# Rescheduling the end of the attention phase and the start of the FFN: last rotary chunk, output-projection order, PE warm-up products and second-layernorm hand-offs

A Trainium2 kernel in raw Bass, reviewed for correctness before it was run.

## The reference

~~~python
import numpy as np
import jax
import jax.numpy as jnp
def _softmax(x, axis=-1):
    return jax.nn.softmax(x, axis=axis)
def _gelu(x):
    return jax.nn.gelu(x, approximate=True)
def _silu(x):
    return jax.nn.silu(x)
def _sigmoid(x):
    return jax.nn.sigmoid(x)
def _layernorm(x, axis=-1, eps=1e-05):
    m = jnp.mean(x, axis=axis, keepdims=True)
    v = jnp.var(x, axis=axis, keepdims=True)
    return (x - m) / jnp.sqrt(v + eps)
def _scatter_add(tgt, idx, src, axis=0):
    return tgt.at[idx].add(src)
def _segment_sum(src, seg, n):
    return jax.ops.segment_sum(src, seg, n)
kernel_name = 'mk_seq_preln_d1_jaxref_r8_e4fd31'
def setup_inputs(seed: int=0):
    np.random.seed(seed)
    _w = jnp.asarray
    def _L0_attn_setup():
        import jax, jax.numpy as jnp
        import numpy as np
        HIDDEN = 256
        NUM_HEADS = 16
        HEAD_DIM = 128
        WINDOW = 128
        ROPE_THETA = 10000.0
        B, L = (1, 512)
        def _apply_rotary(x, cos, sin):
            d2 = x.shape[-1] // 2
            x1, x2 = (x[..., :d2], x[..., d2:])
            return jnp.concatenate([x1 * cos - x2 * sin, x2 * cos + x1 * sin], axis=-1)
        key = jax.random.key(seed)
        k0, k1, k2, k3, k4 = jax.random.split(key, 5)
        s = 1.0 / np.sqrt(HIDDEN)
        return {'hidden_states': jax.random.normal(k0, (B, L, HIDDEN), dtype=jnp.float32), 'wq': jax.random.normal(k1, (HIDDEN, NUM_HEADS * HEAD_DIM), dtype=jnp.float32) * s, 'wk': jax.random.normal(k2, (HIDDEN, NUM_HEADS * HEAD_DIM), dtype=jnp.float32) * s, 'wv': jax.random.normal(k3, (HIDDEN, NUM_HEADS * HEAD_DIM), dtype=jnp.float32) * s, 'wo': jax.random.normal(k4, (NUM_HEADS * HEAD_DIM, HIDDEN), dtype=jnp.float32) * s}
    _L0_attn_in = _L0_attn_setup()
    def _L0_ffn_setup():
        import jax, jax.numpy as jnp
        import numpy as np
        EPS = 1e-08
        def _bit_quant(w):
            scale = jnp.maximum(jnp.mean(jnp.abs(w)), EPS)
            w_ternary = jnp.clip(jnp.round(w / scale), -1.0, 1.0)
            return w + jax.lax.stop_gradient(w_ternary - w)
        key = jax.random.key(seed)
        k = jax.random.split(key, 5)
        emb, dff = (256, 1024)
        B, S = (4, 256)
        x = jax.random.normal(k[0], (B, S, emb), dtype=jnp.float32)
        w1 = jax.random.normal(k[1], (dff, emb), dtype=jnp.float32) * 0.02
        b1 = jax.random.normal(k[2], (dff,), dtype=jnp.float32) * 0.02
        w2 = jax.random.normal(k[3], (emb, dff), dtype=jnp.float32) * 0.02
        b2 = jax.random.normal(k[4], (emb,), dtype=jnp.float32) * 0.02
        return {'x': x, 'w1': w1, 'b1': b1, 'w2': w2, 'b2': b2}
    _L0_ffn_in = _L0_ffn_setup()
    _d = {'L0_attn_hidden_states': _L0_attn_in['hidden_states'], 'L0_attn_wq': _L0_attn_in['wq'], 'L0_attn_wk': _L0_attn_in['wk'], 'L0_attn_wv': _L0_attn_in['wv'], 'L0_attn_wo': _L0_attn_in['wo'], 'L0_ffn_w1': _L0_ffn_in['w1'], 'L0_ffn_b1': _L0_ffn_in['b1'], 'L0_ffn_w2': _L0_ffn_in['w2'], 'L0_ffn_b2': _L0_ffn_in['b2']}
    _x0 = _d['L0_attn_hidden_states']
    _d['L0_attn_hidden_states'] = jax.random.normal(jax.random.fold_in(jax.random.key(seed), 1), (1, 1024, 256), dtype=_x0.dtype)
    del _x0
    return _d
def reference(L0_attn_hidden_states, L0_attn_wq, L0_attn_wk, L0_attn_wv, L0_attn_wo, L0_ffn_w1, L0_ffn_b1, L0_ffn_w2, L0_ffn_b2):
    def _L0_attn_ref(hidden_states, wq, wk, wv, wo):
        import jax, jax.numpy as jnp
        import numpy as np
        HIDDEN = 256
        NUM_HEADS = 16
        HEAD_DIM = 128
        WINDOW = 128
        ROPE_THETA = 10000.0
        B, L = (1, 512)
        def _apply_rotary(x, cos, sin):
            d2 = x.shape[-1] // 2
            x1, x2 = (x[..., :d2], x[..., d2:])
            return jnp.concatenate([x1 * cos - x2 * sin, x2 * cos + x1 * sin], axis=-1)
        Bsz, Ln, _ = hidden_states.shape
        dtype = hidden_states.dtype
        scale = HEAD_DIM ** (-0.5)
        def split_heads(x):
            return x.reshape(Bsz, Ln, NUM_HEADS, HEAD_DIM).transpose(0, 2, 1, 3)
        q = split_heads(hidden_states @ wq)
        k = split_heads(hidden_states @ wk)
        v = split_heads(hidden_states @ wv)
        inv_freq = 1.0 / ROPE_THETA ** (jnp.arange(0, HEAD_DIM, 2, dtype=jnp.float32) / HEAD_DIM)
        pos = jnp.arange(Ln, dtype=jnp.float32)
        freqs = pos[:, None] * inv_freq[None, :]
        cos = jnp.cos(freqs).astype(dtype)
        sin = jnp.sin(freqs).astype(dtype)
        q = _apply_rotary(q, cos, sin)
        k = _apply_rotary(k, cos, sin)
        q_pos = jnp.arange(Ln)[:, None]
        k_pos = jnp.arange(Ln)[None, :]
        valid = (k_pos > q_pos - WINDOW) & (k_pos <= q_pos)
        neg = jnp.finfo(dtype).min
        attn = jnp.einsum('bhqd,bhkd->bhqk', q, k) * scale
        attn = jnp.where(valid, attn, neg)
        attn = jax.nn.softmax(attn, axis=-1)
        out = jnp.einsum('bhqk,bhkd->bhqd', attn, v)
        out = out.transpose(0, 2, 1, 3).reshape(Bsz, Ln, NUM_HEADS * HEAD_DIM)
        return out @ wo
    def _L0_ffn_ref(x, w1, b1, w2, b2):
        import jax, jax.numpy as jnp
        import numpy as np
        EPS = 1e-08
        def _bit_quant(w):
            scale = jnp.maximum(jnp.mean(jnp.abs(w)), EPS)
            w_ternary = jnp.clip(jnp.round(w / scale), -1.0, 1.0)
            return w + jax.lax.stop_gradient(w_ternary - w)
        w1q = _bit_quant(w1)
        w2q = _bit_quant(w2)
        h = jnp.einsum('bsd,fd->bsf', x, w1q) + b1
        h = jax.nn.gelu(h, approximate=False)
        return jnp.einsum('bsf,df->bsd', h, w2q) + b2
    x = L0_attn_hidden_states
    x = x + _L0_attn_ref(_layernorm(x, axis=-1), L0_attn_wq, L0_attn_wk, L0_attn_wv, L0_attn_wo)
    x = x + _L0_ffn_ref(_layernorm(x, axis=-1), L0_ffn_w1, L0_ffn_b1, L0_ffn_w2, L0_ffn_b2)
    return x
_drawn_inputs = setup_inputs
def setup_inputs(seed=0):
    import zlib
    import numpy as np
    out = dict(_drawn_inputs(seed))
    spreads = {}
    factors = {'L0_ffn_b1': 42.62, 'L0_ffn_b2': 64.0}
    for name, (base, spread) in spreads.items():
        noise = np.random.default_rng([zlib.crc32(name.encode()), seed]).standard_normal(out[name].shape)
        drawn = base * np.exp(spread * noise) if base else spread * noise
        out[name] = jnp.asarray(drawn.astype(out[name].dtype))
    for name, factor in factors.items():
        out[name] = (out[name] * factor).astype(out[name].dtype)
    return out
~~~

## The kernel before

This version passed the check below.

Parts that the change does not touch are left out, as marked.

~~~python
from contextlib import ExitStack
import concourse.bass as bass
from concourse import mybir
P = 128
ALU = mybir.AluOpType
ACT = mybir.ActivationFunctionType
AX = mybir.AxisListType
F32 = mybir.dt.float32
F32R = mybir.dt.float32r
BIG = 3.4028234663852886e38
def preln_block_kernel(nc, x, wq, wk, wv, wo, w1t, b1, w2t, b2, cos_t, sin_t, in_prev, mask_t, ident, out):
    T, D = x.shape
    HD = P
    HEADS = wq.shape[1] // HD
    PAIRS = HEADS // 2
    NT = T // P
    KD = D // P
    F = w1t.shape[1]
    NF = F // P
    HALF = T // 2
    SCALE = float(HD) ** -0.5
    EPS_LN = 1e-5
    EPS_Q = 1e-8
    NW = D * F
    CHUNKS = 4 * HEADS
    LAST = 8 * PAIRS - 1
    assert T == 1024 and D == 256 and F == 1024
    with ExitStack() as ctx:
        def sb(name, shape, dt=F32):
            return ctx.enter_context(nc.sbuf_tensor(name, shape, dt))
        def bank(name):
            return ctx.enter_context(nc.psum_tensor(name, [P, 512], F32))
        def sem(name):
            return ctx.enter_context(nc.semaphore(name))
# ... lines 35 to 90 left out
        PR = [bank(f"PR{i}") for i in range(2)]
        SC = [bank(f"SC{i}") for i in range(2)]
        PT = bank("PT")
        OT = bank("OT")
        VO = [bank(f"VO{i}") for i in range(2)]
# ... lines 96 to 163 left out
        def hi_by(k):
            return (1, k // 4 + 1) if k % 4 == 3 else (0, k - k // 4 + 1)
        def lo_by(k):
            return k % 2, k // 2 + 1
        LAST_STEPS = 5
        block = ctx.enter_context(nc.Block())
        @block.sync
        def _(sp):
# ... lines 172 to 180 left out
            def load_o(pair):
                s = wo[bass.ds(pair * 2 * HD, 2 * HD), :].rearrange("(a p) n -> p a n", p=P)
                sp.dma_start(o_raw[:], s).then_inc(o_in, 16)
            def load_tables(half):
                hs = slice(half * HALF, (half + 1) * HALF)
                sp.dma_start(cos_sb[:, hs], cos_t[:, hs]).then_inc(tab_in[half], 16)
                sp.dma_start(sin_sb[:, hs], sin_t[:, hs]).then_inc(tab_in[half], 16)
            def swap(m, c):
                sp.wait_ge(proj_copied, m + 1)
                for to, fr in ((0, HD // 2), (HD // 2, 0)):
                    sp.dma_start(swapped[c][to:to + HD // 2, :],
                                 turn[c][fr:fr + HD // 2, :]).then_inc(swap_in[c], 16)
            def pair_steps(pair, ahead, first=False):
                for s in range(8):
                    if not (ahead == 0 and s >= 4):
                        swap(8 * pair + s + 4, s % 4)
                    if first and s in (1, 2):
                        sp.wait_ge(rot_done, 2)
                        h = NF // 2
                        fs = slice((s - 1) * h, s * h)
# ... lines 201 to 240 left out
            sp.dma_start(b2_sb[:], b2.rearrange("(a d) -> a d", a=1).broadcast_to([P, D])).then_inc(bias_in, 16)
            pair_steps(0, 2, True)
            with sp.Fori(1, PAIRS - 2) as pair:
                pair_steps(pair, 2)
            pair_steps(PAIRS - 2, 1)
            pair_steps(PAIRS - 1, 0)
            for c in range(NT // 2):
                sp.wait_ge(fin_done, c + 1)
                sp.dma_start(ov[:, 2 * c:2 * c + 2], final[:, 2 * c:2 * c + 2]).then_inc(out_done, 16)
            sp.wait_ge(out_done, 16 * (NT // 2))
        @block.tensor
        def _(pe):
            mm = nc.tensor.matmul
            def transpose_x(ln, half):
                banks = (SC, PR)[ln]
                if ln == 1 and half == 0:
                    pe.wait_ge(mean_read, 2)
                if half == 1:
                    pe.wait_ge(xt_lo_done, ln * 4 + 2)
                for t in range(4):
                    pe.wait_ge(xn_ready, ln * NT + half * 4 + t + 1)
                    for kd in range(KD):
                        tr = nc.tensor.transpose(banks[kd][:, t * P:(t + 1) * P],
                                                 xnorm[:, half * 4 + t, kd * P:(kd + 1) * P], ident_sb[:])
                        if t == 3:
                            tr.then_inc(xt_ready, 1)
            def warm_up(products):
                for _ in range(products):
                    mm(VO[0][:, 0:P], mean_ones[:], mean_ones[:], start=True, stop=True)
            def project(head, a, c, m):
                if c == 0:
                    pe.wait_ge(qklo_done, head + 1)
                if not (isinstance(m, int) and m < 2):
                    pe.wait_ge(proj_copied, m - 1)
                n = 0
                for kd in range(KD):
                    for wt, xt in ((qk_lo[a], xT_hi), (qk_hi[a], xT_lo), (qk_hi[a], xT_hi)):
                        last = mm(PR[c % 2][:], wt[:, c % 2, kd], xt[:, kd, half_of(c)],
                                  start=(n == 0), stop=(n == 3 * KD - 1))
                        n += 1
                last.then_inc(proj_done, 1)
            def project_v(pair, c, v):
                if c == 0:
                    pe.wait_ge(vlo_done, pair + 1)
# ... lines 285 to 288 left out
                for i in range(2):
                    t = 2 * c + i
                    n = 0
                    for kd in range(KD):
                        for xt, wt in ((xT_hi, v_lo), (xT_lo, v_hi), (xT_hi, v_hi)):
                            last = mm(VO[c % 2][:, i * 256:(i + 1) * 256], xt[:, kd, t * P:(t + 1) * P], wt[:, kd],
                                      start=(n == 0), stop=(n == 3 * KD - 1))
                            n += 1
                last.then_inc(v_done, 1)
            def scores(n, head, a, j):
# ... lines 299 to 304 left out
                for i in range(2):
# ... lines 306 to 309 left out
                    for p_, (q, k) in enumerate(terms):
                        last = mm(SC[j % 2][:, o0:(i + 1) * 256], q[:, t * P:(t + 1) * P], k[:, k0 * P:(t + 1) * P],
                                  start=(p_ == 0), stop=(p_ == 2))
                last.then_inc(scores_done, 1)
            def transpose_probs(n, j):
# ... lines 315 to 319 left out
                last.then_inc(pt_done, 1)
            def weigh_v(n, pair, a, j):
                pe.wait_ge(pt_masked, n + 1)
                pe.wait_ge(v_copied, 4 * pair + j + 1)
                if not (isinstance(n, int) and n == 0):
                    pe.wait_ge(otlo_done, n)
                for i in range(2):
                    t = 2 * j + i
                    b0 = 1 if t == 0 else 0
                    for b in range(b0, 2):
                        last = mm(OT[:, i * P:(i + 1) * P], v_sb[:, t - 1 + b, a * HD:(a + 1) * HD],
                                  probsT[:, i, b], start=(b == b0), stop=(b == 1))
                last.then_inc(pv_done, 1)
            def project_out(pair, c, w, last_pair=False):
                if c == 0:
                    pe.wait_ge(olo_done, pair + 1)
# ... lines 336 to 340 left out
                for i in range(2):
                    t = 2 * c + i
                    n = 0
                    for a in range(2):
                        for ot, wt in ((oT_hi(a), o_lo), (oT_lo(a), o_hi), (oT_hi(a), o_hi)):
                            last = mm(VO[c % 2][:, i * 256:(i + 1) * 256], ot[:, t * P:(t + 1) * P], wt[:, a],
                                      start=(n == 0), stop=(n == 5))
                            n += 1
                last.then_inc(wo_done, 1)
            def means_of_abs(n):
                pe.wait_ge(abs_done, 8)
                pe.wait_ge(proj_copied, n + 3)
                mm(PR[0][:, 0:8], mean_ones[:], abs_sum[:].rearrange("p k i -> p (k i)"),
                   start=True, stop=True).then_inc(mean_done, 1)
            def pair_steps(pair, first, last):
                for s in range(LAST_STEPS if last else 8):
                    n = 8 * pair + s
                    a, j = s // 4, s % 4
                    pa, pj = before(s)
                    if not (first and s == 0):
                        transpose_probs(n - 1, pj)
                    if not (last and s >= 4):
                        project(2 * pair + a + 1, 1 - a, j, n + 4)
                    if 1 <= s <= 4 and not first:
                        project_out(pair - 1, s - 1, 4 * pair - 5 + s)
                    if first and s < 2:
                        project_v(0, s + 2, s + 2)
                    if s == 0 and not first:
                        project_v(pair, 3, 4 * pair + 3)
                    if s >= 5 and not last:
                        project_v(pair + 1, s - 5, 4 * pair + s - 1)
                    if s % 2 == 0:
                        scores(n + 1, 2 * pair + (s + 1) // 4, (s + 1) // 4 % 2, (s + 1) % 4)
                    if not (first and s == 0):
                        weigh_v(n - 1, pair if s > 0 else pair - 1, pa, pj)
                    if s % 2 == 1:
                        scores(n + 1, 2 * pair + (s + 1) // 4, (s + 1) // 4 % 2, (s + 1) % 4)
                    if s == 3 and last:
                        means_of_abs(n)
            pe.wait_ge(consts_set, 1)
            warm_up(14)
            pe.wait_ge(ident_in, 16)
            transpose_x(0, 0)
            warm_up(7)
            pe.wait_ge(xt_lo_done, 2)
            project(0, 0, 0, 0)
            project(0, 0, 1, 1)
            transpose_x(0, 1)
            project_v(0, 0, 0)
            pe.wait_ge(xt_lo_done, 4)
            project(0, 0, 2, 2)
            project(0, 0, 3, 3)
            project_v(0, 1, 1)
            scores(0, 0, 0, 0)
            pair_steps(0, True, False)
            with pe.Fori(1, PAIRS - 1) as pair:
                pair_steps(pair, False, False)
            pair_steps(PAIRS - 1, False, True)
            transpose_probs(LAST - 3, 0)
            scores(LAST - 1, 2 * PAIRS - 1, 1, 2)
            weigh_v(LAST - 3, PAIRS - 1, 1, 0)
            scores(LAST, 2 * PAIRS - 1, 1, 3)
            transpose_probs(LAST - 2, 1)
            project_out(PAIRS - 1, 0, 4 * PAIRS - 4, True)
            weigh_v(LAST - 2, PAIRS - 1, 1, 1)
            transpose_probs(LAST - 1, 2)
            weigh_v(LAST - 1, PAIRS - 1, 1, 2)
            transpose_probs(LAST, 3)
            project_out(PAIRS - 1, 1, 4 * PAIRS - 3, True)
            weigh_v(LAST, PAIRS - 1, 1, 3)
            project_out(PAIRS - 1, 2, 4 * PAIRS - 2, True)
            transpose_x(1, 0)
            project_out(PAIRS - 1, 3, 4 * PAIRS - 1)
            hb = [SC[0], SC[1], VO[0], VO[1]]
            for half in range(2):
                pe.wait_ge(xt_lo_done, 4 + 2 * half + 2)
                for f in range(NF):
                    k = half * NF + f
                    if k in (0, NF // 2):
                        pe.wait_ge(tern_done[0 if k == 0 else 2], 1)
                    if k in (2, 3):
                        pe.wait_ge(wo_added, 4 * PAIRS - 3 + k)
                    if k >= 4:
                        pe.wait_ge(gelu_done, k - 3)
                    for kd in range(KD):
                        for p_, xt in enumerate((xT_lo, xT_hi)):
                            last = mm(hb[k % 4][:], w1_sb[:, kd, f * P:(f + 1) * P],
                                      xt[:, kd, half * HALF:(half + 1) * HALF],
                                      start=(kd == 0 and p_ == 0), stop=(kd == KD - 1 and p_ == 1))
                    last.then_inc(h_done, 1)
                    if k == 5:
                        transpose_x(1, 1)
            yb = [OT, PT, PR[0], PR[1]]
            pe.wait_ge(tern_done[1], 1)
            for c in range(NT // 2):
                pe.wait_ge(glo_done[0], (c // 2 + 1) * NF // 2)
                pe.wait_ge(glo_done[1], (c // 2 + 1) * NF // 2)
                for i in range(2):
                    t = 2 * c + i
                    for f in range(NF):
                        for p_, gt in enumerate((gT_lo, gT_hi)):
                            last = mm(yb[c][:, i * 256:(i + 1) * 256], gt[:, f, t * P:(t + 1) * P], w2_sb[:, f],
                                      start=(f == 0 and p_ == 0), stop=(f == NF - 1 and p_ == 1))
                last.then_inc(y_done, 1)
        @block.scalar
        def _(act):
            copy = nc.scalar.copy
            def xt_hi(ln, half):
                banks = (SC, PR)[ln]
                for kd in range(KD):
                    act.wait_ge(xt_ready, ln * 4 + half * 2 + kd + 1)
                    copy(xT_hi[:, kd, half * HALF:(half + 1) * HALF], banks[kd][:]).then_inc(xt_hi_done, 1)
            def qkhi(a, loads, head, reused):
                act.wait_ge(qk_in[a], 32 * loads)
# ... lines 455 to 467 left out
            def copy_proj(c, m):
                act.wait_ge(proj_done, m + 1)
                if not (isinstance(m, int) and m < 4):
                    act.wait_ge(rotlo_done, m - 3)
                copy(turn[c][:], PR[c % 2][:]).then_inc(proj_copied, 1)
            def rothi(a, c, m):
                act.wait_ge(rot_done, m + 1)
                copy(rot_hi(a, c % 2)[:, half_of(c)], turn[c][:]).then_inc(rothi_done, 1)
            def exps(n, j):
                act.wait_ge(negmax_done, n + 1)
# ... lines 478 to 487 left out
            def copy_v(c, v):
                act.wait_ge(v_done, v + 1)
                copy(v_sb[:, 2 * c:2 * c + 2], VO[c % 2][:].rearrange("p (t n) -> p t n", t=2)).then_inc(v_copied, 1)
            def ot_hi(n, a, j):
                act.wait_ge(pv_done, n + 1)
                copy(oT_hi(a)[:, 2 * j * P:(2 * j + 2) * P], OT[:, 0:256]).then_inc(othi_done, 1)
            def abs_sums(k, i):
# ... lines 495 to 498 left out
                nc.scalar.activation(dest[:, cs], raw[:, cs], ACT.Abs,
                                     accum_out=abs_sum[:, k, i:i + 1]).then_inc(abs_done, 1)
            def pair_steps(pair, first, last):
                for s in range(LAST_STEPS if last else 8):
                    n = 8 * pair + s
                    m = n + 4
                    a, j = s // 4, s % 4
                    if not (first and s == 0):
                        a2, c2 = before(s + 4, 2)
                        rothi(a2, c2, m - 2)
                    exps(n, j)
                    if first and s == 0:
                        scale_probs(n, j)
                        rothi(0, 2, 2)
                    if not (last and s >= 4):
                        copy_proj(j, m)
                    if not (first and s == 0):
                        scale_probs(n, j)
                        ot_hi(n - 1, *before(s))
                    if s == 0 and not first:
                        copy_v(2, 4 * pair + 2)
                    if s == 1 and not first:
                        copy_v(3, 4 * pair + 3)
                    if s < 2 and first:
                        copy_v(s + 2, s + 2)
                    if s >= 6 and not last:
                        copy_v(s - 6, 4 * pair + s - 2)
                    if s == 1 and not last:
                        qkhi(0, pair + 2, 2 * pair + 2, True)
                    if s == 5 and not last:
                        qkhi(1, pair + 2, 2 * pair + 3, True)
                    if s == 3 and not last:
                        vhi(pair + 1, True)
                    if s == (4 if last else 6):
                        ohi(pair, not first)
                    if first:
                        abs_sums(s // 4, s % 4)
            nc.scalar.preload_act_table(ACT.Exp)
            qkhi(0, 1, 0, False)
            vhi(0, False)
            xt_hi(0, 0)
            qkhi(1, 1, 1, False)
            copy_proj(0, 0)
            copy_proj(1, 1)
# ... lines 543 to 548 left out
            copy_v(1, 1)
            pair_steps(0, True, False)
            with act.Fori(1, PAIRS - 1) as pair:
                pair_steps(pair, False, False)
            pair_steps(PAIRS - 1, False, True)
            rothi(1, 3, CHUNKS - 1)
            exps(LAST - 2, 1)
# ... lines 556 to 565 left out
            xt_hi(1, 0)
            act.wait_ge(bias_in, 32)
            hb = [SC[0], SC[1], VO[0], VO[1]]
            for k in range(2 * NF):
                f = k % NF
                act.wait_ge(h_done, k + 1)
                if k >= 4:
                    by, count = lo_by(k - 4)
                    act.wait_ge(glo_done[by], count)
                nc.scalar.activation(gelu_tmp[k % 4][:], hb[k % 4][:], ACT.Gelu,
                                     bias=b1_sb[:, f:f + 1]).then_inc(gelu_done, 1)
                if k % 4 == 3:
                    hs = slice((k // NF) * HALF, (k // NF + 1) * HALF)
                    act.wait_ge(gelu_done, k + 1)
                    copy(gT_hi[:, f, hs], gelu_tmp[k % 4][:]).then_inc(ghi_done[1], 1)
                if k == 5:
                    xt_hi(1, 1)
        @block.vector
        def _(dve):
            tt = nc.vector.tensor_tensor
            def norm_stats(ln, half):
                hs = slice(half * 4, half * 4 + 4)
                for t in range(half * 4, half * 4 + 4):
                    if ln == 0 and t % 2 == 0:
                        dve.wait_ge(x_in[t // 2], 16)
                    if ln == 1 and t % 2 == 0:
                        dve.wait_ge(wo_added, 4 * PAIRS - 3 + t // 2)
                    nc.vector.bn_stats(stats[:, t], xres[:, t]).then_inc(bn_done, 1)
                for t in range(half * 4, half * 4 + 4):
                    dve.wait_ge(bn_done, ln * NT + t + 1)
                    nc.vector.bn_aggr(mv[:, t], stats[:, t]).then_inc(aggr_done, 1)
                dve.wait_ge(aggr_done, ln * NT + half * 4 + 4)
                nc.vector.tensor_scalar(var_eps[:, hs], mv[:, hs, 1], EPS_LN, None, ALU.add).then_inc(var_ready, 1)
            def normalise(ln, half):
                dve.wait_ge(rstd_ready, 2 * ln + half + 1)
                for t in range(half * 4, half * 4 + 4):
                    nc.vector.tensor_scalar(xnorm[:, t], xres[:, t], mv[:, t, 0:1], rstd[:, t:t + 1],
                                            ALU.subtract, ALU.mult).then_inc(xn_ready, 1)
            def xt_lo(ln, half):
                banks = (SC, PR)[ln]
                hs = slice(half * HALF, (half + 1) * HALF)
                for kd in range(KD):
                    dve.wait_ge(xt_hi_done, ln * 4 + half * 2 + kd + 1)
                    tt(xT_lo[:, kd, hs], banks[kd][:], xT_hi[:, kd, hs].bitcast(F32),
                       ALU.subtract).then_inc(xt_lo_done, 1)
            def times_cos(c, m, swaps):
                dve.wait_ge(swap_in[c], 32 * swaps)
                tt(turn[c][:], turn[c][:], cos_sb[:, half_of(c)], ALU.mult).then_inc(cos_done, 1)
            def early_cos(c):
                if c == 0:
                    dve.wait_ge(tab_in[0], 32)
                dve.wait_ge(proj_copied, c + 1)
                tt(cos_product[:, c * HALF:(c + 1) * HALF], turn[c][:], cos_sb[:, half_of(c)],
                   ALU.mult).then_inc(cos_done, 1)
            def rotate(c):
                if c == 3:
                    dve.wait_ge(rot_done, 3)
                if c < 2:
                    product = cos_product[:, c * HALF:(c + 1) * HALF]
                    dve.wait_ge(cos_done, c + 1)
                    dve.wait_ge(swap_in[c], 32)
                else:
                    product = turn[c][:]
                    times_cos(c, c, 1)
                tt(swapped[c][:], swapped[c][:], sin_sb[:, half_of(c)], ALU.mult).then_inc(sin_done, 1)
                dve.wait_ge(sin_done, c + 1)
                tt(turn[c][:], product, swapped[c][:], ALU.add).then_inc(rot_done, 1)
            def rotlo(a, c, m):
                dve.wait_ge(rothi_done, m + 1)
                tt(rot_lo(a, c % 2)[:, half_of(c)], turn[c][:], rot_hi(a, c % 2)[:, half_of(c)].bitcast(F32),
                   ALU.subtract).then_inc(rotlo_done, 1)
            def merge(n, j, first_in_loop):
# ... lines 638 to 658 left out
            def mask_pt(n):
                dve.wait_ge(pt_done, n + 1)
                if not (isinstance(n, int) and n == 0):
                    dve.wait_ge(pv_done, n)
                tt(probsT[:], PT[:, 0:256].rearrange("p (i q) -> p i q", i=2).unsqueeze(2).broadcast_to([P, 2, 2, P]),
                   mask_sb[:].unsqueeze(1).broadcast_to([P, 2, 2, P]), ALU.mult).then_inc(pt_masked, 1)
            def ot_lo(n, a, j):
                dve.wait_ge(othi_done, n + 1)
                ts = slice(2 * j * P, (2 * j + 2) * P)
                tt(oT_lo(a)[:, ts], OT[:, 0:256], oT_hi(a)[:, ts].bitcast(F32), ALU.subtract).then_inc(otlo_done, 1)
            def add_out(c, w):
                dve.wait_ge(wo_done, w + 1)
                ts = slice(2 * c, 2 * c + 2)
                tt(xres[:, ts], VO[c % 2][:].rearrange("p (t d) -> p t d", t=2), xres[:, ts], ALU.add).then_inc(wo_added, 1)
            def thresholds():
                dve.wait_ge(mean_done, 1)
                for k in range(2):
                    nc.vector.tensor_reduce(mean_abs[:, k:k + 1], PR[0][:, 4 * k:4 * k + 4], AX.X,
                                            ALU.add).then_inc(mean_read, 1)
                dve.wait_ge(mean_read, 2)
                nc.vector.tensor_scalar(thr[:, :, 0], mean_abs[:], EPS_Q, 0.5, ALU.max, ALU.mult)
                nc.vector.tensor_scalar(thr[:, :, 1], mean_abs[:], EPS_Q, -0.5, ALU.max, ALU.mult).then_inc(thr_done, 1)
            def ternary_w1(part):
                raw = w1_raw[:].rearrange("p (k f) -> p k f", k=KD)[:, :, F // 2:]
                dest = w1_sb[:, :, F // 2:]
# ... lines 684 to 686 left out
                else:
                    dve.wait_ge(below_done[2], 1)
                    nc.vector.scalar_tensor_tensor(dest, raw, thr[:, 0, 0:1], dest.bitcast(F32), ALU.is_gt,
                                                   ALU.subtract).then_inc(tern_done[2], 1)
            def ternary_w2():
                dest = w2_sb[:].rearrange("p a b -> p (a b)")
                dve.wait_ge(below_done[1], 1)
                nc.vector.scalar_tensor_tensor(dest, w2_raw[:], thr[:, 1, 0:1], dest.bitcast(F32), ALU.is_gt,
                                               ALU.subtract).then_inc(tern_done[1], 1)
            def pair_steps(pair, first, last):
                for s in range(LAST_STEPS if last else 8):
                    n = 8 * pair + s
                    m = n + 4
                    j = s % 4
                    merge(n, j, s < 2 and not isinstance(n, int))
                    if not (first and s == 0):
                        mask_pt(n - 1)
                    if first and s == 0:
                        inverse_sum(n, j)
                        rotate(3)
                        rotlo(0, 2, 2)
                    else:
                        rotlo(*before(s + 4, 2), m - 2)
                        inverse_sum(n, j)
                    if not (first and s == 0):
                        c1 = (s - 1) % 4
                        times_cos(c1, m - 1, 2 * pair + (s + 3) // 4 + 1)
                    if 1 <= s <= 4 and not first:
                        add_out(s - 1, 4 * pair - 5 + s)
                    if not (first and s == 0):
                        ot_lo(n - 1, *before(s))
                    if s == 3 and last:
                        thresholds()
            nc.vector.memset(mean_ones[:], 1.0 / NW)
            nc.vector.memset(minus_half[:], -0.5).then_inc(consts_set, 1)
            norm_stats(0, 0)
            normalise(0, 0)
            xt_lo(0, 0)
            norm_stats(0, 1)
            early_cos(0)
            normalise(0, 1)
            early_cos(1)
            xt_lo(0, 1)
            rotate(0)
            rotate(1)
            rotlo(0, 0, 0)
            rotlo(0, 1, 1)
            dve.wait_ge(tab_in[1], 32)
            times_cos(2, 2, 1)
            dve.wait_ge(nothing_set, 1)
            dve.wait_ge(mask_in, 32)
            pair_steps(0, True, False)
            with dve.Fori(1, PAIRS - 1) as pair:
                pair_steps(pair, False, False)
            pair_steps(PAIRS - 1, False, True)
            merge(LAST - 2, 1, False)
            rotlo(1, 3, CHUNKS - 1)
            mask_pt(LAST - 3)
            inverse_sum(LAST - 2, 1)
            ot_lo(LAST - 3, 1, 0)
            merge(LAST - 1, 2, False)
            mask_pt(LAST - 2)
            inverse_sum(LAST - 1, 2)
            merge(LAST, 3, False)
            ternary_w1(0)
            inverse_sum(LAST, 3)
            ot_lo(LAST - 2, 1, 1)
            mask_pt(LAST - 1)
            add_out(0, 4 * PAIRS - 4)
            ot_lo(LAST - 1, 1, 2)
            mask_pt(LAST)
            add_out(1, 4 * PAIRS - 3)
            norm_stats(1, 0)
            ternary_w1(1)
            normalise(1, 0)
            ot_lo(LAST, 1, 3)
            add_out(2, 4 * PAIRS - 2)
            xt_lo(1, 0)
            add_out(3, 4 * PAIRS - 1)
            norm_stats(1, 1)
            def ghi(k):
                hs = slice((k // NF) * HALF, (k // NF + 1) * HALF)
                dve.wait_ge(gelu_done, k + 1)
                nc.vector.tensor_copy(gT_hi[:, k % NF, hs], gelu_tmp[k % 4][:]).then_inc(ghi_done[0], 1)
            def glo(k):
                hs = slice((k // NF) * HALF, (k // NF + 1) * HALF)
                by, count = hi_by(k)
                dve.wait_ge(ghi_done[by], count)
                tt(gT_lo[:, k % NF, hs], gelu_tmp[k % 4][:], gT_hi[:, k % NF, hs].bitcast(F32),
                   ALU.subtract).then_inc(glo_done[0], 1)
            ghi(0)
            normalise(1, 1)
            for k in range(2 * NF):
                if (k + 1) % 4 != 3 and k + 1 < 2 * NF:
                    ghi(k + 1)
                if k % 2 == 0:
                    glo(k)
                if k == 4:
                    xt_lo(1, 1)
                if k == 8:
                    ternary_w2()
            yb = [OT, PT, PR[0], PR[1]]
            dve.wait_ge(b2_added, NT)
            for c in range(NT // 2):
                dve.wait_ge(y_done, c + 1)
                tt(final[:, 2 * c:2 * c + 2], yb[c][:].rearrange("p (t d) -> p t d", t=2), xres[:, 2 * c:2 * c + 2],
                   ALU.add).then_inc(fin_done, 1)
        @block.gpsimd
        def _(pool):
            tt = nc.gpsimd.tensor_tensor
            def rsqrt(ln, half):
                hs = slice(half * 4, half * 4 + 4)
                pool.wait_ge(var_ready, 2 * ln + half + 1)
                tt(rstd[:, hs], var_eps[:, hs], minus_half[:, hs], ALU.pow).then_inc(rstd_ready, 1)
            def qklo(a, head):
                pool.wait_ge(qkhi_done, head + 1)
                tt(qk_lo[a][:], qk_raw[a][:], qk_hi[a][:].bitcast(F32), ALU.subtract).then_inc(qklo_done, 1)
            def vlo(pair):
                pool.wait_ge(vhi_done, pair + 1)
                tt(v_lo[:], v_raw[:], v_hi[:].bitcast(F32), ALU.subtract).then_inc(vlo_done, 1)
            def olo(pair):
                pool.wait_ge(ohi_done, pair + 1)
                tt(o_lo[:], o_raw[:], o_hi[:].bitcast(F32), ALU.subtract).then_inc(olo_done, 1)
            def rotate(c, m, swaps):
                pool.wait_ge(swap_in[c], 32 * swaps)
                tt(swapped[c][:], swapped[c][:], sin_sb[:, half_of(c)], ALU.mult).then_inc(sin_done, 1)
                pool.wait_ge(cos_done, m + 1)
                pool.wait_ge(sin_done, m + 1)
                tt(turn[c][:], turn[c][:], swapped[c][:], ALU.add).then_inc(rot_done, 1)
            def ternary_w1(step):
                raw = w1_raw[:].rearrange("p (k f) -> p k f", k=KD)[:, :, :F // 2]
                dest = w1_sb[:, :, :F // 2]
                kd = step % KD
                if step == 0:
                    pool.wait_ge(thr_done, 1)
                if step < KD:
                    nc.gpsimd.tensor_scalar(dest[:, kd], raw[:, kd], thr[:, 0, 1:2], None,
                                            ALU.is_lt).then_inc(below_done[0], 1)
                elif step < 2 * KD:
                    nc.gpsimd.tensor_scalar(raw[:, kd], raw[:, kd], thr[:, 0, 0:1], None,
                                            ALU.is_gt).then_inc(above_done, 1)
                else:
                    pool.wait_ge(below_done[0], KD)
                    pool.wait_ge(above_done, KD)
                    tt(dest, raw, dest.bitcast(F32), ALU.subtract).then_inc(tern_done[0], 1)
            def below_w2():
                dest = w2_sb[:].rearrange("p a b -> p (a b)")
                nc.gpsimd.tensor_scalar(dest, w2_raw[:], thr[:, 1, 1:2], None, ALU.is_lt).then_inc(below_done[1], 1)
            def pair_steps(pair, first, last):
                for s in range(LAST_STEPS if last else 8):
                    m = 8 * pair + s + 4
                    if first and s == 1:
                        pool.wait_ge(rot_done, 4)
                    if not (first and s == 0):
                        rotate((s - 1) % 4, m - 1, 2 * pair + (s + 3) // 4 + 1)
                    if s == 1 and not last:
                        qklo(0, 2 * pair + 2)
                    if s == 5 and not last:
                        qklo(1, 2 * pair + 3)
                    if s == 3 and not last:
                        vlo(pair + 1)
                    if s == (4 if last else 6):
                        olo(pair)
            nc.gpsimd.memset(nothing[:], -BIG).then_inc(nothing_set, 1)
            pool.wait_ge(consts_set, 1)
            rsqrt(0, 0)
            qklo(0, 0)
            rsqrt(0, 1)
            vlo(0)
            qklo(1, 1)
            pool.wait_ge(tab_in[1], 32)
            pool.wait_ge(rot_done, 2)
            rotate(2, 2, 1)
            pair_steps(0, True, False)
            with pool.Fori(1, PAIRS - 1) as pair:
                pair_steps(pair, False, False)
            pair_steps(PAIRS - 1, False, True)
            for step in range(2 * KD + 1):
                ternary_w1(step)
            rsqrt(1, 0)
            below_w2()
            rsqrt(1, 1)
            pool.wait_ge(bias_in, 32)
            for k in range(2 * NF):
                hs = slice((k // NF) * HALF, (k // NF + 1) * HALF)
                if k % 2 == 1:
                    by, count = hi_by(k)
                    pool.wait_ge(ghi_done[by], count)
                    tt(gT_lo[:, k % NF, hs], gelu_tmp[k % 4][:], gT_hi[:, k % NF, hs].bitcast(F32),
                       ALU.subtract).then_inc(glo_done[1], 1)
                if k % 2 == 0:
                    t = k // 2
                    pool.wait_ge(xn_ready, NT + t + 1)
                    tt(xres[:, t], xres[:, t], b2_sb[:], ALU.add).then_inc(b2_added, 1)
def tables(T, HD):
    import numpy as np
# ... lines 883 to 888 left out
    mask_t = np.concatenate([prev.T, ~prev.T], 1)
    return {"cos_t": np.concatenate([c, c], 0), "sin_t": np.concatenate([-s, s], 0),
            "in_prev": prev.astype(np.int32), "mask_t": mask_t.astype(np.float32), "ident": np.eye(HD, dtype=np.float32)}
def kernel(L0_attn_hidden_states, L0_attn_wq, L0_attn_wk, L0_attn_wv, L0_attn_wo, L0_ffn_w1, L0_ffn_b1, L0_ffn_w2,
# ... lines 893 to 900 left out
    arrays = {k: np.ascontiguousarray(v) for k, v in arrays.items()}
    nc = bacc.Bacc("TRN2", target_bir_lowering=False, num_devices=1)
    args = {k: nc.dram_tensor(f"in_{k}", v.shape, mybir.dt.from_np(v.dtype), kind="ExternalInput").ap()
            for k, v in arrays.items()}
    out = nc.dram_tensor("out_y", x[0].shape, F32, kind="ExternalOutput").ap()
    preln_block_kernel(nc, out=out, **args)
    r = run(nc, [{f"in_{k}": v for k, v in arrays.items()}], core_ids=[0])
    return r.results[0]["out_y"].reshape(x.shape)
~~~

## The change

The change shortens the critical path between the last attention pair and the FFN. The last rotary chunk is finished on the vector engine, with GpSimd supplying only the sine product. Output projections, residual adds and the second layernorm are moved to where their inputs become ready. Four throwaway products into `PR[0]` keep the PE busy while it waits for the last scores, and the second half of the layernormed input is transposed one FFN tile earlier.

~~~diff
--- before.py
+++ after.py
@@ -252,10 +252,8 @@
         def _(pe):
             mm = nc.tensor.matmul
             def transpose_x(ln, half):
                 banks = (SC, PR)[ln]
-                if ln == 1 and half == 0:
-                    pe.wait_ge(mean_read, 2)
                 if half == 1:
                     pe.wait_ge(xt_lo_done, ln * 4 + 2)
                 for t in range(4):
                     pe.wait_ge(xn_ready, ln * NT + half * 4 + t + 1)
@@ -263,11 +261,11 @@
                         tr = nc.tensor.transpose(banks[kd][:, t * P:(t + 1) * P],
                                                  xnorm[:, half * 4 + t, kd * P:(kd + 1) * P], ident_sb[:])
                         if t == 3:
                             tr.then_inc(xt_ready, 1)
-            def warm_up(products):
+            def keep_warm(bank, products):
                 for _ in range(products):
-                    mm(VO[0][:, 0:P], mean_ones[:], mean_ones[:], start=True, stop=True)
+                    mm(bank[:, 0:P], mean_ones[:], mean_ones[:], start=True, stop=True)
             def project(head, a, c, m):
                 if c == 0:
                     pe.wait_ge(qklo_done, head + 1)
                 if not (isinstance(m, int) and m < 2):
@@ -377,12 +375,12 @@
                         scores(n + 1, 2 * pair + (s + 1) // 4, (s + 1) // 4 % 2, (s + 1) % 4)
                     if s == 3 and last:
                         means_of_abs(n)
             pe.wait_ge(consts_set, 1)
-            warm_up(14)
+            keep_warm(VO[0], 14)
             pe.wait_ge(ident_in, 16)
             transpose_x(0, 0)
-            warm_up(7)
+            keep_warm(VO[0], 7)
             pe.wait_ge(xt_lo_done, 2)
             project(0, 0, 0, 0)
             project(0, 0, 1, 1)
             transpose_x(0, 1)
@@ -396,18 +394,20 @@
             with pe.Fori(1, PAIRS - 1) as pair:
                 pair_steps(pair, False, False)
             pair_steps(PAIRS - 1, False, True)
             transpose_probs(LAST - 3, 0)
+            pe.wait_ge(mean_read, 2)
+            keep_warm(PR[0], 4)
             scores(LAST - 1, 2 * PAIRS - 1, 1, 2)
             weigh_v(LAST - 3, PAIRS - 1, 1, 0)
             scores(LAST, 2 * PAIRS - 1, 1, 3)
             transpose_probs(LAST - 2, 1)
+            weigh_v(LAST - 2, PAIRS - 1, 1, 1)
             project_out(PAIRS - 1, 0, 4 * PAIRS - 4, True)
-            weigh_v(LAST - 2, PAIRS - 1, 1, 1)
             transpose_probs(LAST - 1, 2)
+            project_out(PAIRS - 1, 1, 4 * PAIRS - 3, True)
             weigh_v(LAST - 1, PAIRS - 1, 1, 2)
             transpose_probs(LAST, 3)
-            project_out(PAIRS - 1, 1, 4 * PAIRS - 3, True)
             weigh_v(LAST, PAIRS - 1, 1, 3)
             project_out(PAIRS - 1, 2, 4 * PAIRS - 2, True)
             transpose_x(1, 0)
             project_out(PAIRS - 1, 3, 4 * PAIRS - 1)
@@ -427,9 +427,9 @@
                             last = mm(hb[k % 4][:], w1_sb[:, kd, f * P:(f + 1) * P],
                                       xt[:, kd, half * HALF:(half + 1) * HALF],
                                       start=(kd == 0 and p_ == 0), stop=(kd == KD - 1 and p_ == 1))
                     last.then_inc(h_done, 1)
-                    if k == 5:
+                    if k == 4:
                         transpose_x(1, 1)
             yb = [OT, PT, PR[0], PR[1]]
             pe.wait_ge(tern_done[1], 1)
             for c in range(NT // 2):
@@ -577,9 +577,9 @@
                 if k % 4 == 3:
                     hs = slice((k // NF) * HALF, (k // NF + 1) * HALF)
                     act.wait_ge(gelu_done, k + 1)
                     copy(gT_hi[:, f, hs], gelu_tmp[k % 4][:]).then_inc(ghi_done[1], 1)
-                if k == 5:
+                if k == 4:
                     xt_hi(1, 1)
         @block.vector
         def _(dve):
             tt = nc.vector.tensor_tensor
@@ -698,8 +698,11 @@
                     n = 8 * pair + s
                     m = n + 4
                     j = s % 4
                     merge(n, j, s < 2 and not isinstance(n, int))
+                    final_chunk = last and s == 4
+                    if final_chunk:
+                        times_cos(3, m - 1, 2 * PAIRS)
                     if not (first and s == 0):
                         mask_pt(n - 1)
                     if first and s == 0:
                         inverse_sum(n, j)
@@ -707,12 +710,15 @@
                         rotlo(0, 2, 2)
                     else:
                         rotlo(*before(s + 4, 2), m - 2)
                         inverse_sum(n, j)
-                    if not (first and s == 0):
+                    if final_chunk:
+                        dve.wait_ge(sin_done, m)
+                        tt(turn[3][:], turn[3][:], swapped[3][:], ALU.add).then_inc(rot_done, 1)
+                    if not (first and s == 0) and not final_chunk:
                         c1 = (s - 1) % 4
                         times_cos(c1, m - 1, 2 * pair + (s + 3) // 4 + 1)
-                    if 1 <= s <= 4 and not first:
+                    if 1 <= s <= 4 and not first and not final_chunk:
                         add_out(s - 1, 4 * pair - 5 + s)
                     if not (first and s == 0):
                         ot_lo(n - 1, *before(s))
                     if s == 3 and last:
@@ -742,8 +748,9 @@
             merge(LAST - 2, 1, False)
             rotlo(1, 3, CHUNKS - 1)
             mask_pt(LAST - 3)
             inverse_sum(LAST - 2, 1)
+            add_out(3, 4 * PAIRS - 5)
             ot_lo(LAST - 3, 1, 0)
             merge(LAST - 1, 2, False)
             mask_pt(LAST - 2)
             inverse_sum(LAST - 1, 2)
@@ -752,17 +759,17 @@
             inverse_sum(LAST, 3)
             ot_lo(LAST - 2, 1, 1)
             mask_pt(LAST - 1)
             add_out(0, 4 * PAIRS - 4)
+            add_out(1, 4 * PAIRS - 3)
+            norm_stats(1, 0)
             ot_lo(LAST - 1, 1, 2)
             mask_pt(LAST)
-            add_out(1, 4 * PAIRS - 3)
-            norm_stats(1, 0)
-            ternary_w1(1)
             normalise(1, 0)
             ot_lo(LAST, 1, 3)
+            ternary_w1(1)
+            xt_lo(1, 0)
             add_out(2, 4 * PAIRS - 2)
-            xt_lo(1, 0)
             add_out(3, 4 * PAIRS - 1)
             norm_stats(1, 1)
             def ghi(k):
                 hs = slice((k // NF) * HALF, (k // NF + 1) * HALF)
@@ -774,15 +781,16 @@
                 dve.wait_ge(ghi_done[by], count)
                 tt(gT_lo[:, k % NF, hs], gelu_tmp[k % 4][:], gT_hi[:, k % NF, hs].bitcast(F32),
                    ALU.subtract).then_inc(glo_done[0], 1)
             ghi(0)
+            glo(0)
             normalise(1, 1)
             for k in range(2 * NF):
                 if (k + 1) % 4 != 3 and k + 1 < 2 * NF:
                     ghi(k + 1)
-                if k % 2 == 0:
+                if k % 2 == 0 and k > 0:
                     glo(k)
-                if k == 4:
+                if k == 3:
                     xt_lo(1, 1)
                 if k == 8:
                     ternary_w2()
             yb = [OT, PT, PR[0], PR[1]]
@@ -806,11 +814,13 @@
                 tt(v_lo[:], v_raw[:], v_hi[:].bitcast(F32), ALU.subtract).then_inc(vlo_done, 1)
             def olo(pair):
                 pool.wait_ge(ohi_done, pair + 1)
                 tt(o_lo[:], o_raw[:], o_hi[:].bitcast(F32), ALU.subtract).then_inc(olo_done, 1)
-            def rotate(c, m, swaps):
+            def rotate(c, m, swaps, final=False):
                 pool.wait_ge(swap_in[c], 32 * swaps)
                 tt(swapped[c][:], swapped[c][:], sin_sb[:, half_of(c)], ALU.mult).then_inc(sin_done, 1)
+                if final:
+                    return
                 pool.wait_ge(cos_done, m + 1)
                 pool.wait_ge(sin_done, m + 1)
                 tt(turn[c][:], turn[c][:], swapped[c][:], ALU.add).then_inc(rot_done, 1)
             def ternary_w1(step):
@@ -837,9 +847,9 @@
                     m = 8 * pair + s + 4
                     if first and s == 1:
                         pool.wait_ge(rot_done, 4)
                     if not (first and s == 0):
-                        rotate((s - 1) % 4, m - 1, 2 * pair + (s + 3) // 4 + 1)
+                        rotate((s - 1) % 4, m - 1, 2 * pair + (s + 3) // 4 + 1, last and s == 4)
                     if s == 1 and not last:
                         qklo(0, 2 * pair + 2)
                     if s == 5 and not last:
                         qklo(1, 2 * pair + 3)
~~~

## The check

The check is the build for the chip, then a run in the instruction-level simulator with its race detector on. The run must end, and the outputs must be finite and agree with the reference within bounds. The ways it can end:

A. it passes
B. a data race: two accesses to the same memory (SBUF, PSUM or DRAM) that nothing orders, a PSUM bank conflict among them
C. a semaphore race: a wait that different increments can meet, or an increment or clear that is not ordered with a wait and can change what the wait sees
D. deadlock or hang: instructions wait on each other for ever, whether the build finds the cycle, the simulator stops, or the run times out
E. NaN or inf turns up in an output or on the way
F. wrong values: finite, but they differ from the reference by more than the check allows
G. a read of memory that was never written or still holds another tile's data, or an access out of bounds
H. the build refuses the kernel: no space, an operand or instruction that the hardware rules do not allow, or a check of the builder such as low-precision accumulation
I. the chip stops the program with an error

## The review, before the run

Constants: PAIRS = 8, LAST = 63, NT = 8, NF = 8. The last pair runs s = 0..4, so n = 56..60, and `final_chunk` is n = 60, m = 64.

**PR[0].** `means_of_abs` writes it at s = 3 and `thresholds()` reads it, raising `mean_read` to 2. `pe.wait_ge(mean_read, 2)` now stands before `keep_warm(PR[0], 4)`. `transpose_x(1, 0)` follows on the same engine, so dropping its own wait is safe. DVE reaches `thresholds()` without needing anything later from PE.

**Semaphore counts for chunk 63.**
- `sin_done`: DVE gives three (m = 0, 1, 3) and GpSimd 61 (m = 2, 4..63). The total of 64 matches `dve.wait_ge(sin_done, m)`.
- `swap_in[3]`: 16 swaps of 32 match `2 * PAIRS`.
- `rot_done`: the 64th increment moves to DVE. GpSimd's 63rd precedes it through `rothi(62)`, `rothi_done` 63 and `rotlo(62)`, so the increments are ordered.

**Tail deadlock.**
- `add_out(1, 29)` needs `project_out(7, 1)`, which needs head outputs through n = 61. `ot_lo(61)` is earlier in DVE.
- `weigh_v(62)` needs `mask_pt(62)`, also earlier. `ot_lo(62)`, `mask_pt(63)` and `ot_lo(63)` then follow in step with PE.
- `xt_lo(1, 0)` needs `transpose_x(1, 0)`, which follows `project_out(7, 2)`. That needs only `add_out(0, 28)` and `ot_lo(62)`.
- The omitted `project_out` waits should fit, because the natural count for c = 1 is `otlo_done` 62.

**VO banks.** `add_out(3, 27)` moves later but still precedes `ot_lo(60)`. `weigh_v(61)` waits for `otlo_done` 61 before `project_out(7, 1)` rewrites `VO[1]`. Safe.

**FFN entry.** `glo(0)` waits for `ghi_done[0]` = 1, and the loop skips k = 0, so its count is unchanged. ACT's gelu 4 needs `glo_done[0]` = 1, and `xt_hi(1, 1)` follows it. DVE's `ghi(4)` then `xt_lo(1, 1)` agrees with that order. PE's transposes wait for `xt_lo_done` 6 and `xn_ready` 13..16. No cycle.

**Numerics, shapes.** The same operations run on the same tiles, so values would not move if ordering held.

**turn[3], the place that deserves least trust.** `times_cos(3, 63, 16)` writes `turn[3]` on DVE and raises `cos_done` to 64. Later in the same step DVE runs `tt(turn[3][:], turn[3][:], swapped[3][:], ALU.add)`, which reads it. The old GpSimd code waited for both `cos_done` and `sin_done`. The new code waits only for `sin_done` 64, whose last increment comes from GpSimd's sine product, and that product no longer waits for the cosine.

Other waits between the two do not close the gap:
- `mask_pt(59)` waits for `pt_done` 60 and `pv_done` 59, which go back to DVE work of step s = 3 or earlier.
- `rotlo(62)` waits for `rothi_done` 63. That goes back to `rot_done` 63, and GpSimd needed only `cos_done` 63 for it, the previous chunk.
- `inverse_sum(60)` presumably waits for `exps(60)`, which waits for `negmax_done` 61 from `merge(60)`, one step before `times_cos`.

So no visible semaphore proves the cosine product has landed. The first-pair `rotate(3)` looks alike, but there DVE waits for its own later sine product, which covers the cosine.

The Trainium skill's "VectorE: DVE Perf Modes" says the drain does not make a same-engine read after write safe without a semaphore, though one intervening operation removed the stale read on silicon. Three operations intervene, so stale values are unlikely. A detector that orders by semaphores would still report the pair. Elsewhere the kernel often waits on its own engine for such reads: `bn_done`, `aggr_done`, `wo_added`, `ghi_done`, and `gelu_done` on ACT.

Two things could save it: a self-wait inside the omitted `inverse_sum`, or a detector that accepts program order within one engine.

Chances: A 27%, B 62%, C 3%, D 4%, E 1%, F 1%, G 1%, H 1%, I 0%.
Forecast: B.

## The result

The version failed with a data race.

~~~text
RaceCondition: Single-core race (core 0)
READ(turn3) without proper synchronization with prior op WRITE(turn3) which is DVE instruction #584, but this READ is only synchronized with DVE instructions through #583.
Prior Instruction I-2700 : DVE TensorTensor wait:S[swap_in3]>=512 out=[dt.float32@turn3_set:[[512, 128], [1, 512]]] in=[dt.float32@turn3_set:[[512, 128], [1, 512]], dt.float32@cos_sb_set+512:[[1024, 128], [1, 512]]] op=AluOpType.mult  update:S[cos_done]++1
Current Instruction I-2709 : DVE TensorTensor wait:S[sin_done]>=64 out=[dt.float32@turn3_set:[[512, 128], [1, 512]]] in=[dt.float32@turn3_set:[[512, 128], [1, 512]], dt.float32@swapped3_set:[[512, 128], [1, 512]]] op=AluOpType.add  update:S[rot_done]++1
~~~

## The repair

A later version passed the same check. Against the failing version:

~~~diff
--- before.py
+++ after.py
@@ -706,18 +706,19 @@
                         mask_pt(n - 1)
                     if first and s == 0:
                         inverse_sum(n, j)
                         rotate(3)
                         rotlo(0, 2, 2)
                     else:
                         rotlo(*before(s + 4, 2), m - 2)
                         inverse_sum(n, j)
                     if final_chunk:
+                        dve.wait_ge(cos_done, m)
                         dve.wait_ge(sin_done, m)
                         tt(turn[3][:], turn[3][:], swapped[3][:], ALU.add).then_inc(rot_done, 1)
                     if not (first and s == 0) and not final_chunk:
                         c1 = (s - 1) % 4
                         times_cos(c1, m - 1, 2 * pair + (s + 3) // 4 + 1)
                     if 1 <= s <= 4 and not first and not final_chunk:
                         add_out(s - 1, 4 * pair - 5 + s)
                     if not (first and s == 0):
                         ot_lo(n - 1, *before(s))
~~~

## Why

The fault is in the `final_chunk` path of DVE's `pair_steps`. With PAIRS = 8 and `LAST_STEPS = 5`, it runs at s = 4 of the last pair, so n = 60 and m = 64.

Two DVE instructions touch `turn[3]` there. First, `times_cos(3, m - 1, 2 * PAIRS)` waits for `swap_in[3]` at 32 × 16 = 512, multiplies `turn[3]` in place and raises `cos_done`. This is I-2700 in the message, with its wait `S[swap_in3]>=512`. Later in the same step comes `dve.wait_ge(sin_done, m)` and then `tt(turn[3][:], turn[3][:], swapped[3][:], ALU.add)`. This is I-2709, with `S[sin_done]>=64`.

The `sin_done` wait covers the other operand, not the cosine product. Its 64th increment comes from GpSimd's sine product on `swapped[3]`. In GpSimd's `rotate` that product stands ahead of `pool.wait_ge(cos_done, m + 1)`, before the change as after it, so it carries no knowledge of this cosine; with `final=True`, `rotate` returns before that wait. Before the change the addition was on GpSimd, behind both waits. The change moved the addition and took over only one of them.

The other waits that DVE meets between the two instructions do not supply the missing order:
- `mask_pt(59)` and `rotlo(62)` trace back to earlier DVE work.
- `inverse_sum(60)` is left out above. If it waits for `exps(60)`, it reaches back through `negmax_done` 61 to `merge(60)`, which is issued just before `times_cos`.

The message gives the cosine product as DVE #584 and the reader as synchronised "through #583", exactly one instruction short. That #583 is the end of `merge(60)` fits the code order, but the bodies of `merge` and `inverse_sum` are not printed, so this detail is inferred.

The repair is one line, `dve.wait_ge(cos_done, m)`, placed before the `sin_done` wait. Its count is exact:
- The early part gives 4 increments: two from `early_cos`, one from `times_cos(2, 2, 1)` and one inside `rotate(3)`.
- Pair 0 gives 7, pairs 1 to 6 give 48, and the last pair gives 5.

The total is 64, and the 64th is this cosine product. All increments come from DVE and the producer stands earlier in DVE's own stream, so the wait can be met and cannot deadlock.

This cures the fault rather than silencing the check. The wait is on the completion semaphore of the write that the addition reads, and it also orders the addition's own write to `turn[3]` after that write.

The rest of the change stands unaltered in the version that passed. The `PR[0]` products, the moved `add_out`, `norm_stats` and `ternary_w1` calls, the reordered projections and the earlier FFN transposes therefore have nothing to do with the failure.

## On a chip

Mostly the checker objects: "VectorE: DVE Perf Modes" in the Trainium skill reports stale same-engine reads when no semaphore separates consecutive operations, but says that one intervening DVE operation removed them, and here at least `mask_pt` and `rotlo` stand between write and read. Stale values are therefore unlikely on silicon, though that observation is no guarantee of order. No chip run of this kernel is shown.

## The review in hindsight

The review was right in letter and cause. The deciding step was to ask which semaphore proves that the cosine product has landed, and to follow each intervening wait back to its newest DVE increment. Its statement that the chain through `exps(60)` ends at `merge(60)`, one step before `times_cos`, agrees with the tool's "through #583" against #584.

It also separated this code from the similar `rotate(3)`, where the awaited `sin_done` increment comes from a DVE instruction issued after the cosine product. The earlier version passed with that form.

Its 27% for a pass rested on two open points: the body of `inverse_sum`, and whether the detector accepts program order within one engine. The run closed both against a pass. The second could have been closed further by the kernel's own habits, which the review listed, such as DVE waiting for `bn_done` and `aggr_done`. One clause was loose: the review says that the sine product "no longer waits for the cosine", but it did not wait for it before the change either; the addition did. The forecast does not rest on that clause.

## What to carry to other kernels

When an operation moves from one engine to another, list every wait it had at its old place and carry each one over, including the wait on a producer that now runs on the same engine. Program order on one engine did not satisfy the race detector here: the read needed a wait that reaches the write's own completion or, as in `rotate(3)`, that of a later DVE compute instruction. For an operation with two inputs, name the semaphore that covers each input separately.
